# Last shift group of the first CIN layer built by SBUF-to-SBUF row DMAs instead of a selection matmul, with the rotation of the replication banks, the lookahead and the small MLP buffers adjusted to match

A Trainium2 kernel in raw Bass, reviewed for correctness before it was run.

## The reference

~~~python
import numpy as np
import jax
import jax.numpy as jnp
def _softmax(x, axis=-1):
    return jax.nn.softmax(x, axis=axis)
def _gelu(x):
    return jax.nn.gelu(x, approximate=True)
def _silu(x):
    return jax.nn.silu(x)
def _sigmoid(x):
    return jax.nn.sigmoid(x)
def _layernorm(x, axis=-1, eps=1e-05):
    m = jnp.mean(x, axis=axis, keepdims=True)
    v = jnp.var(x, axis=axis, keepdims=True)
    return (x - m) / jnp.sqrt(v + eps)
def _scatter_add(tgt, idx, src, axis=0):
    return tgt.at[idx].add(src)
def _segment_sum(src, seg, n):
    return jax.ops.segment_sum(src, seg, n)
kernel_name = 'mk_dlrm_tower_d1_rec_r8_f91a1b'
def setup_inputs(seed: int=0):
    np.random.seed(seed)
    _w = jnp.asarray
    def _rec_inputs():
        import jax
        import jax.numpy as jnp
        _tk = jax.random.key(seed)
        dense_ctx = jax.random.normal(jax.random.fold_in(_tk, 190), (2048, 16), jnp.float32)
        ids = jnp.stack([jax.random.randint(jax.random.fold_in(_tk, 200 + f), (2048,), 0, v, jnp.int32) for f, v in enumerate([1000, 1000, 125000, 12500, 12500, 1000, 125000, 12500, 125000, 12500, 1000, 1250, 125000, 125000, 1000, 12500, 125000, 1000, 1250, 1250, 125000, 125000, 12500, 12500, 1000, 1000, 125000, 1250, 125000, 125000, 12500, 12500, 1000, 125000, 1000, 125000, 12500, 1000, 12500])], axis=1)
        tbl_0 = 0.05 * jax.random.normal(jax.random.fold_in(_tk, 500 + 0), (1000, 16), jnp.float32)
        tbl_1 = 0.05 * jax.random.normal(jax.random.fold_in(_tk, 500 + 1), (1000, 16), jnp.float32)
        tbl_2 = 0.05 * jax.random.normal(jax.random.fold_in(_tk, 500 + 2), (125000, 16), jnp.float32)
        tbl_3 = 0.05 * jax.random.normal(jax.random.fold_in(_tk, 500 + 3), (12500, 16), jnp.float32)
        tbl_4 = 0.05 * jax.random.normal(jax.random.fold_in(_tk, 500 + 4), (12500, 16), jnp.float32)
        tbl_5 = 0.05 * jax.random.normal(jax.random.fold_in(_tk, 500 + 5), (1000, 16), jnp.float32)
        tbl_6 = 0.05 * jax.random.normal(jax.random.fold_in(_tk, 500 + 6), (125000, 16), jnp.float32)
        tbl_7 = 0.05 * jax.random.normal(jax.random.fold_in(_tk, 500 + 7), (12500, 16), jnp.float32)
        tbl_8 = 0.05 * jax.random.normal(jax.random.fold_in(_tk, 500 + 8), (125000, 16), jnp.float32)
        tbl_9 = 0.05 * jax.random.normal(jax.random.fold_in(_tk, 500 + 9), (12500, 16), jnp.float32)
        tbl_10 = 0.05 * jax.random.normal(jax.random.fold_in(_tk, 500 + 10), (1000, 16), jnp.float32)
        tbl_11 = 0.05 * jax.random.normal(jax.random.fold_in(_tk, 500 + 11), (1250, 16), jnp.float32)
        tbl_12 = 0.05 * jax.random.normal(jax.random.fold_in(_tk, 500 + 12), (125000, 16), jnp.float32)
        tbl_13 = 0.05 * jax.random.normal(jax.random.fold_in(_tk, 500 + 13), (125000, 16), jnp.float32)
        tbl_14 = 0.05 * jax.random.normal(jax.random.fold_in(_tk, 500 + 14), (1000, 16), jnp.float32)
        tbl_15 = 0.05 * jax.random.normal(jax.random.fold_in(_tk, 500 + 15), (12500, 16), jnp.float32)
        tbl_16 = 0.05 * jax.random.normal(jax.random.fold_in(_tk, 500 + 16), (125000, 16), jnp.float32)
        tbl_17 = 0.05 * jax.random.normal(jax.random.fold_in(_tk, 500 + 17), (1000, 16), jnp.float32)
        tbl_18 = 0.05 * jax.random.normal(jax.random.fold_in(_tk, 500 + 18), (1250, 16), jnp.float32)
        tbl_19 = 0.05 * jax.random.normal(jax.random.fold_in(_tk, 500 + 19), (1250, 16), jnp.float32)
        tbl_20 = 0.05 * jax.random.normal(jax.random.fold_in(_tk, 500 + 20), (125000, 16), jnp.float32)
        tbl_21 = 0.05 * jax.random.normal(jax.random.fold_in(_tk, 500 + 21), (125000, 16), jnp.float32)
        tbl_22 = 0.05 * jax.random.normal(jax.random.fold_in(_tk, 500 + 22), (12500, 16), jnp.float32)
        tbl_23 = 0.05 * jax.random.normal(jax.random.fold_in(_tk, 500 + 23), (12500, 16), jnp.float32)
        tbl_24 = 0.05 * jax.random.normal(jax.random.fold_in(_tk, 500 + 24), (1000, 16), jnp.float32)
        tbl_25 = 0.05 * jax.random.normal(jax.random.fold_in(_tk, 500 + 25), (1000, 16), jnp.float32)
        tbl_26 = 0.05 * jax.random.normal(jax.random.fold_in(_tk, 500 + 26), (125000, 16), jnp.float32)
        tbl_27 = 0.05 * jax.random.normal(jax.random.fold_in(_tk, 500 + 27), (1250, 16), jnp.float32)
        tbl_28 = 0.05 * jax.random.normal(jax.random.fold_in(_tk, 500 + 28), (125000, 16), jnp.float32)
        tbl_29 = 0.05 * jax.random.normal(jax.random.fold_in(_tk, 500 + 29), (125000, 16), jnp.float32)
        tbl_30 = 0.05 * jax.random.normal(jax.random.fold_in(_tk, 500 + 30), (12500, 16), jnp.float32)
        tbl_31 = 0.05 * jax.random.normal(jax.random.fold_in(_tk, 500 + 31), (12500, 16), jnp.float32)
        tbl_32 = 0.05 * jax.random.normal(jax.random.fold_in(_tk, 500 + 32), (1000, 16), jnp.float32)
        tbl_33 = 0.05 * jax.random.normal(jax.random.fold_in(_tk, 500 + 33), (125000, 16), jnp.float32)
        tbl_34 = 0.05 * jax.random.normal(jax.random.fold_in(_tk, 500 + 34), (1000, 16), jnp.float32)
        tbl_35 = 0.05 * jax.random.normal(jax.random.fold_in(_tk, 500 + 35), (125000, 16), jnp.float32)
        tbl_36 = 0.05 * jax.random.normal(jax.random.fold_in(_tk, 500 + 36), (12500, 16), jnp.float32)
        tbl_37 = 0.05 * jax.random.normal(jax.random.fold_in(_tk, 500 + 37), (1000, 16), jnp.float32)
        tbl_38 = 0.05 * jax.random.normal(jax.random.fold_in(_tk, 500 + 38), (12500, 16), jnp.float32)
        _rk = jax.random.fold_in(_tk, 7)
        W_top1 = 0.0606339 * jax.random.normal(jax.random.fold_in(_tk, 801), (272, 512), jnp.float32)
        W_top2 = 0.0441942 * jax.random.normal(jax.random.fold_in(_tk, 802), (512, 256), jnp.float32)
        W_top3 = 0.0625 * jax.random.normal(jax.random.fold_in(_tk, 803), (256, 1), jnp.float32)
        b_top1 = jnp.zeros((512,), jnp.float32)
        b_top2 = jnp.zeros((256,), jnp.float32)
        return (dense_ctx, ids, tbl_0, tbl_1, tbl_2, tbl_3, tbl_4, tbl_5, tbl_6, tbl_7, tbl_8, tbl_9, tbl_10, tbl_11, tbl_12, tbl_13, tbl_14, tbl_15, tbl_16, tbl_17, tbl_18, tbl_19, tbl_20, tbl_21, tbl_22, tbl_23, tbl_24, tbl_25, tbl_26, tbl_27, tbl_28, tbl_29, tbl_30, tbl_31, tbl_32, tbl_33, tbl_34, tbl_35, tbl_36, tbl_37, tbl_38, W_top1, b_top1, W_top2, b_top2, W_top3)
    dense_ctx, ids, tbl_0, tbl_1, tbl_2, tbl_3, tbl_4, tbl_5, tbl_6, tbl_7, tbl_8, tbl_9, tbl_10, tbl_11, tbl_12, tbl_13, tbl_14, tbl_15, tbl_16, tbl_17, tbl_18, tbl_19, tbl_20, tbl_21, tbl_22, tbl_23, tbl_24, tbl_25, tbl_26, tbl_27, tbl_28, tbl_29, tbl_30, tbl_31, tbl_32, tbl_33, tbl_34, tbl_35, tbl_36, tbl_37, tbl_38, W_top1, b_top1, W_top2, b_top2, W_top3 = _rec_inputs()
    def _L0_rec_setup():
        import jax, jax.numpy as jnp
        import numpy as np
        NUM_FIELD = 39
        CIN_SIZE = [128, 128]
        EMBED_DIM = 16
        BATCH = 256
        key = jax.random.key(seed)
        k1, k2, k3 = jax.random.split(key, 3)
        x_emb = jax.random.normal(k1, (BATCH, NUM_FIELD, EMBED_DIM), dtype=jnp.float32)
        W0 = jax.random.normal(k2, (CIN_SIZE[0], NUM_FIELD * NUM_FIELD), dtype=jnp.float32) * 0.02
        W1 = jax.random.normal(k3, (CIN_SIZE[1], CIN_SIZE[0] * NUM_FIELD), dtype=jnp.float32) * 0.02
        return {'x_emb': x_emb, 'W0': W0, 'W1': W1}
    _L0_rec_all = _L0_rec_setup()
    _L0_rec_in = {k: v for k, v in _L0_rec_all.items() if k in ('W0', 'W1')}
    del _L0_rec_all
    return {'dense_ctx': dense_ctx, 'ids': ids, 'tbl_0': tbl_0, 'tbl_1': tbl_1, 'tbl_2': tbl_2, 'tbl_3': tbl_3, 'tbl_4': tbl_4, 'tbl_5': tbl_5, 'tbl_6': tbl_6, 'tbl_7': tbl_7, 'tbl_8': tbl_8, 'tbl_9': tbl_9, 'tbl_10': tbl_10, 'tbl_11': tbl_11, 'tbl_12': tbl_12, 'tbl_13': tbl_13, 'tbl_14': tbl_14, 'tbl_15': tbl_15, 'tbl_16': tbl_16, 'tbl_17': tbl_17, 'tbl_18': tbl_18, 'tbl_19': tbl_19, 'tbl_20': tbl_20, 'tbl_21': tbl_21, 'tbl_22': tbl_22, 'tbl_23': tbl_23, 'tbl_24': tbl_24, 'tbl_25': tbl_25, 'tbl_26': tbl_26, 'tbl_27': tbl_27, 'tbl_28': tbl_28, 'tbl_29': tbl_29, 'tbl_30': tbl_30, 'tbl_31': tbl_31, 'tbl_32': tbl_32, 'tbl_33': tbl_33, 'tbl_34': tbl_34, 'tbl_35': tbl_35, 'tbl_36': tbl_36, 'tbl_37': tbl_37, 'tbl_38': tbl_38, 'W_top1': W_top1, 'b_top1': b_top1, 'W_top2': W_top2, 'b_top2': b_top2, 'W_top3': W_top3, 'L0_rec_W0': _L0_rec_in['W0'], 'L0_rec_W1': _L0_rec_in['W1']}
def reference(dense_ctx, ids, tbl_0, tbl_1, tbl_2, tbl_3, tbl_4, tbl_5, tbl_6, tbl_7, tbl_8, tbl_9, tbl_10, tbl_11, tbl_12, tbl_13, tbl_14, tbl_15, tbl_16, tbl_17, tbl_18, tbl_19, tbl_20, tbl_21, tbl_22, tbl_23, tbl_24, tbl_25, tbl_26, tbl_27, tbl_28, tbl_29, tbl_30, tbl_31, tbl_32, tbl_33, tbl_34, tbl_35, tbl_36, tbl_37, tbl_38, W_top1, b_top1, W_top2, b_top2, W_top3, L0_rec_W0, L0_rec_W1):
    import jax
    import jax.numpy as jnp
    def _L0_rec_ref(x_emb, W0, W1):
        import jax, jax.numpy as jnp
        import numpy as np
        NUM_FIELD = 39
        CIN_SIZE = [128, 128]
        EMBED_DIM = 16
        BATCH = 256
        B, F, D = x_emb.shape
        x = x_emb
        outs = []
        for W in (W0, W1):
            last = x.shape[1]
            inter = (x[:, :, None, :] * x_emb[:, None, :, :]).reshape(B, last * F, D)
            x = jnp.einsum('bid,hi->bhd', inter, W)
            outs.append(x.sum(axis=-1))
        return jnp.concatenate(outs, axis=-1)
    e = jnp.stack([tbl_0[ids[:, 0]], tbl_1[ids[:, 1]], tbl_2[ids[:, 2]], tbl_3[ids[:, 3]], tbl_4[ids[:, 4]], tbl_5[ids[:, 5]], tbl_6[ids[:, 6]], tbl_7[ids[:, 7]], tbl_8[ids[:, 8]], tbl_9[ids[:, 9]], tbl_10[ids[:, 10]], tbl_11[ids[:, 11]], tbl_12[ids[:, 12]], tbl_13[ids[:, 13]], tbl_14[ids[:, 14]], tbl_15[ids[:, 15]], tbl_16[ids[:, 16]], tbl_17[ids[:, 17]], tbl_18[ids[:, 18]], tbl_19[ids[:, 19]], tbl_20[ids[:, 20]], tbl_21[ids[:, 21]], tbl_22[ids[:, 22]], tbl_23[ids[:, 23]], tbl_24[ids[:, 24]], tbl_25[ids[:, 25]], tbl_26[ids[:, 26]], tbl_27[ids[:, 27]], tbl_28[ids[:, 28]], tbl_29[ids[:, 29]], tbl_30[ids[:, 30]], tbl_31[ids[:, 31]], tbl_32[ids[:, 32]], tbl_33[ids[:, 33]], tbl_34[ids[:, 34]], tbl_35[ids[:, 35]], tbl_36[ids[:, 36]], tbl_37[ids[:, 37]], tbl_38[ids[:, 38]]], axis=1)
    z = _L0_rec_ref(e, L0_rec_W0, L0_rec_W1)
    z = z.reshape(z.shape[0], -1)
    h = jnp.concatenate([z, dense_ctx], axis=1)
    h = jnp.maximum(h @ W_top1 + b_top1, 0.0)
    h = jnp.maximum(h @ W_top2 + b_top2, 0.0)
    y = h @ W_top3
    return y
_drawn_inputs = setup_inputs
def setup_inputs(seed=0):
    import zlib
    import numpy as np
    out = dict(_drawn_inputs(seed))
    spreads = {'b_top1': (0.0, 0.1), 'b_top2': (0.0, 0.1)}
    factors = {'tbl_0': 8.0,
     'tbl_1': 8.0,
     'tbl_2': 8.0,
     'tbl_3': 8.0,
     'tbl_4': 8.0,
     'tbl_5': 8.0,
     'tbl_6': 8.0,
     'tbl_7': 8.0,
     'tbl_8': 8.0,
     'tbl_9': 8.0,
     'tbl_10': 8.0,
     'tbl_11': 8.0,
     'tbl_12': 8.0,
     'tbl_13': 8.0,
     'tbl_14': 8.0,
     'tbl_15': 8.0,
     'tbl_16': 8.0,
     'tbl_17': 8.0,
     'tbl_18': 8.0,
     'tbl_19': 8.0,
     'tbl_20': 8.0,
     'tbl_21': 8.0,
     'tbl_22': 8.0,
     'tbl_23': 8.0,
     'tbl_24': 8.0,
     'tbl_25': 8.0,
     'tbl_26': 8.0,
     'tbl_27': 8.0,
     'tbl_28': 8.0,
     'tbl_29': 8.0,
     'tbl_30': 8.0,
     'tbl_31': 8.0,
     'tbl_32': 8.0,
     'tbl_33': 8.0,
     'tbl_34': 8.0,
     'tbl_35': 8.0,
     'tbl_36': 8.0,
     'tbl_37': 8.0,
     'tbl_38': 8.0,
     'L0_rec_W1': 8.0}
    for name, (base, spread) in spreads.items():
        noise = np.random.default_rng([zlib.crc32(name.encode()), seed]).standard_normal(out[name].shape)
        drawn = base * np.exp(spread * noise) if base else spread * noise
        out[name] = jnp.asarray(drawn.astype(out[name].dtype))
    for name, factor in factors.items():
        out[name] = (out[name] * factor).astype(out[name].dtype)
    return out
~~~

## The kernel before

This version passed the check below.

~~~python
import numpy as np
import concourse.bass as bass
from concourse import mybir
from contextlib import ExitStack
F = 39
D = 16
B = 2048
H = 128
SHIFTS = (F + 1) // 2
PER_TILE = 3
KT = -(-SHIFTS // PER_TILE)
ROWS = PER_TILE * F
TB = 128
TILES = B // TB
CB = 32
COLS = CB * D
CPT = TB // CB
TPI = 2
CPI = CPT * TPI
NB = TB * TPI
ITERS = B // NB
Q = COLS // 128
QB = CB // Q
FO = F + 1
ET = 4
DPB = D // ET
H1, H2 = 512, 256
M1, M2 = H1 // 128, H2 // 128
ET_STEPS = ((2, 3), (2, 4), (2, 5), (2, 6))
MLP1_STEPS = ((6, 0), (6, 1), (6, 2), (6, 4), (6, 5), (6, 6))
MLP2_STEPS = ((7, 1), (7, 2), (7, 3), (7, 4))
MLP3_STEP = (7, 6)
LO_RING = 2
RING = 4
REPS = KT + 1
REP_BANKS = 3
LAYER1 = ((0, 2, 1, 1, 1, 1, 1),) + 3 * ((2, 1, 1, 1, 1, 1, 1),) + ((2, 2, 1, 1, 1, 1, 0),)
def after(engine, semaphore, value):
    if isinstance(value, int) and value <= 0:
        return
    engine.wait_ge(semaphore, value)
def rows_of(k):
    return min(PER_TILE, SHIFTS - k * PER_TILE) * F
def fields_at(c, k):
    if not 1 <= c <= len(LAYER1):
        return range(0)
    first = sum(map(sum, LAYER1[:c - 1])) + sum(LAYER1[c - 1][:k])
    return range(first, first + LAYER1[c - 1][k])
def rep_bank(c, item):
    n = c * REPS + item
    return n % REP_BANKS if n + 1 < CPI * REPS else (n - 2) % REP_BANKS
def rep_before(c, item):
    bank, back = rep_bank(c, item), 0
    while True:
        item -= 1
        if item < 0:
            item, c, back = KT, (c - 1) % CPI, back + 1
        if rep_bank(c, item) == bank:
            return back, item
def chunk_after(it, c):
    return (it, c + 1) if c + 1 < CPI else (it + 1, 0)
def chunk_before(it, c):
    return (it, c - 1) if c else (it - 1, CPI - 1)
def cin_tower(nc, dense_t, ids, tables, w_top1, b_top1, w_top2, b_top2, w_top3, w0, w1,
              select, identity, e_scratch, out):
    f32, f32r, i32 = mybir.dt.float32, mybir.dt.float32r, mybir.dt.int32
    ALU = mybir.AluOpType
    ACT = mybir.ActivationFunctionType
    ctx = ExitStack()
    with ctx:
        def sb(name, shape, dt=f32):
            return ctx.enter_context(nc.sbuf_tensor(name, shape, dt))
        def ps(name, shape, dt=f32):
            return ctx.enter_context(nc.psum_tensor(name, shape, dt))
        def sem(name):
            return ctx.enter_context(nc.semaphore(name))
        SELECTED = ROWS + SHIFTS * F
        select_r = sb("select_r", [2 * FO, SELECTED], f32r)
        ident = sb("ident", [128, 128])
        w0_hi = sb("w0_hi", [ROWS, KT, H], f32r)
        w0_lo = sb("w0_lo", [ROWS, KT, H], f32r)
        w1T = sb("w1T", [H, F, H])
        wt1_cin = sb("wt1_cin", [128, 2, H1])
        wt1_dense = sb("wt1_dense", [D, H1])
        wt2 = sb("wt2", [128, M1, H2])
        wt3 = sb("wt3", [128, M2])
        bias1 = sb("bias1", [128, M1])
        bias2 = sb("bias2", [128, M2])
        ids_sb = [sb(f"ids_sb{n}", [128, F], i32) for n in range(2)]
        e_rows = [sb(f"e_rows{n}", [128, F * D]) for n in range(2)]
        e_parts = sb("e_parts", [128, D, 2, FO])
        eT = [sb(f"eT{n}", [2 * FO, TB, D], f32r) for n in range(2)]
        e3 = [sb(f"e3_{n}", [ROWS, COLS]) for n in range(2)]
        products = sb("products", [ROWS, RING, COLS])
        product_hi = sb("product_hi", [ROWS, RING, COLS], f32r)
        product_lo = sb("product_lo", [ROWS, LO_RING, COLS], f32r)
        x1 = sb("x1", [H, COLS])
        x1T_hi = sb("x1T_hi", [128, Q, H], f32r)
        x1T_lo = sb("x1T_lo", [128, Q, H], f32r)
        e_diag = [sb(f"e_diag{n}", [128, QB, Q, 2, FO], f32r) for n in range(2)]
        G = sb("G", [H, FO, 2 * NB])
        staging = G[:, :, :].rearrange("p f b -> p (f b)")
        w0_both = staging[0:ROWS, 0:2 * KT * H].rearrange("p (a k h) -> p a k h", a=2, k=KT)
        w0_sum = w0_both[:, 0, :, :]
        select_f = staging[0:2 * FO, 2 * KT * H:2 * KT * H + SELECTED]
        z2 = sb("z2", [H, NB])
        dense_now = sb("dense_now", [D, NB])
        h1 = sb("h1", [128, M1, NB])
        h2 = sb("h2", [128, M2, NB])
        y = sb("y", [1, NB])
        rep_ps = [ps(f"rep_ps{n}", [128, COLS]) for n in range(REP_BANKS)]
        x1_ps = ps("x1_ps", [H, COLS])
        aux_ps = ps("aux_ps", [128, 512])
        g_ps = [ps(f"g_ps{n}", [128, QB * FO]) for n in range(2)]
        mlp_ps = ps("mlp_ps", [128, 2, NB])
        consts_loaded = sem("consts_loaded")
        w0_loaded = sem("w0_loaded")
        w1_loaded = sem("w1_loaded")
        dense_loaded = sem("dense_loaded")
        mlp_loaded = sem("mlp_loaded")
        select_ready = sem("select_ready")
        w0_step = sem("w0_step")
        w0_split = sem("w0_split")
        ids_loaded = [sem(f"ids_loaded{n}") for n in range(2)]
        gathered = [sem(f"gathered{n}") for n in range(2)]
        tiles_begun = sem("tiles_begun")
        e_hi_ready = sem("e_hi_ready")
        split_done = sem("split_done")
        eT_in_ps = sem("eT_in_ps")
        eT_ready = sem("eT_ready")
        e3_in_ps = sem("e3_in_ps")
        e3_ready = sem("e3_ready")
        rep_in_ps = sem("rep_in_ps")
        product_ready = sem("product_ready")
        hi_ready = sem("hi_ready")
        lo_ready = sem("lo_ready")
        contracted = sem("contracted")
        x1_ready = sem("x1_ready")
        e_stored = sem("e_stored")
        e_diag_ready = [sem(f"e_diag_ready{n}") for n in range(2)]
        x1T_in_ps = sem("x1T_in_ps")
        x1T_hi_ready = sem("x1T_hi_ready")
        x1T_lo_ready = sem("x1T_lo_ready")
        g_in_ps = sem("g_in_ps")
        e_diag_free = sem("e_diag_free")
        g_ready = sem("g_ready")
        z2_in_ps = sem("z2_in_ps")
        z2_ready = sem("z2_ready")
        h1_in_ps = sem("h1_in_ps")
        h1_ready = sem("h1_ready")
        h2_in_ps = sem("h2_in_ps")
        h2_ready = sem("h2_ready")
        y_in_ps = sem("y_in_ps")
        y_ready = sem("y_ready")
        y_stored = sem("y_stored")
        block = ctx.enter_context(nc.Block())
        @block.sync
        def _(sp):
            for slot in range(TPI):
                sp.dma_start(ids_sb[slot][:, :], ids[slot * TB:(slot + 1) * TB, :]).then_inc(ids_loaded[slot], 16)
            sp.dma_start(ident[:, :], identity).then_inc(consts_loaded, 16)
            sp.dma_start(select_f, select).then_inc(consts_loaded, 16)
            sp.dma_start(w0_both, w0).then_inc(w0_loaded, 16)
            sp.dma_start(w1T[:, :, :], w1).then_inc(w1_loaded, 16)
            sp.dma_start(wt1_cin[:, :, :], w_top1[0:2 * H, :].rearrange("(k p) n -> p k n", p=128)).then_inc(mlp_loaded, 16)
            sp.dma_start(wt1_dense[:, :], w_top1[2 * H:2 * H + D, :]).then_inc(mlp_loaded, 16)
            sp.dma_start(wt2[:, :, :], w_top2.rearrange("(k p) n -> p k n", p=128)).then_inc(mlp_loaded, 16)
            sp.dma_start(wt3[:, :], w_top3).then_inc(mlp_loaded, 16)
            sp.dma_start(bias1[:, :], b_top1).then_inc(mlp_loaded, 16)
            sp.dma_start(bias2[:, :], b_top2).then_inc(mlp_loaded, 16)
            def store_parts(t, first_row):
                sp.wait_ge(split_done, t + 1)
                sp.dma_start(e_scratch[bass.ds(first_row, TB), :, :], e_parts[:, :, :, :].rearrange("b d q f -> b d (q f)")).then_inc(e_stored, 16)
            def spread(it, c):
                g = it * CPI + c
                if isinstance(it, int) and g == 0:
                    sp.wait_ge(e_stored, 16)
                sp.wait_ge(e_diag_free, g + 1)
                rows = e_scratch[bass.ds(it * NB + c * CB, CB), :, :].rearrange("(q b) d x -> b d q x", b=QB)
                for b in range(QB):
                    sp.dma_start(e_diag[c % 2][b * D:(b + 1) * D, b, :, :, :].rearrange("p q a f -> p q (a f)").bitcast(f32),
                                 rows[b]).then_inc(e_diag_ready[c % 2], 16)
            def load_dense(it):
                after(sp, h1_in_ps, 2 * it)
                sp.dma_start(dense_now[:, :], dense_t[:, bass.ds(it * NB, NB)]).then_inc(dense_loaded, 16)
            def store_y(it):
                sp.wait_ge(y_ready, it + 1)
                sp.dma_start(out.rearrange("b o -> o b")[:, bass.ds(it * NB, NB)], y[:, :]).then_inc(y_stored, 16)
            def body(it, first=False, final=False):
                for c in range(CPI):
                    spread(it, c)
                    if c % CPT == 1 and not (final and c >= CPT):
                        store_parts(it * TPI + c // CPT + 1, it * NB + (c // CPT + 1) * TB)
                    if c == 2 and not first:
                        load_dense(it - 1)
                    if c % CPT == 0 and not final:
                        slot = c // CPT
                        sp.wait_ge(gathered[slot], (it + 1) * (16 * F))
                        sp.dma_start(ids_sb[slot][:, :], ids[bass.ds((it + 1) * NB + slot * TB, TB), :]).then_inc(ids_loaded[slot], 16)
                if not first:
                    store_y(it - 1)
            store_parts(0, 0)
            body(0, first=True)
            with sp.Fori(1, ITERS - 1) as it:
                body(it)
            body(ITERS - 1, final=True)
            load_dense(ITERS - 1)
            store_y(ITERS - 1)
            sp.wait_ge(y_stored, 16 * ITERS)
        @block.gpsimd
        def _(pool):
            def body(it):
                for slot in range(TPI):
                    pool.wait_ge(ids_loaded[slot], it * 16 + 16)
                    after(pool, split_done, (it - 1) * TPI + slot + 1)
                    pool.sem_inc(tiles_begun, 1)
                    for f in range(F):
                        nc.gpsimd.indirect_dma_start(
                            out=e_rows[slot][:, f * D:(f + 1) * D], out_offset=None, in_=tables[f],
                            in_offset=bass.IndirectOffsetOnAxis(ap=ids_sb[slot][:, f:f + 1], axis=0),
                        ).then_inc(gathered[slot], 16)
            body(0)
            with pool.Fori(1, ITERS) as it:
                body(it)
        @block.tensor
        def _(pe):
            def columns(c):
                return eT[c // CPT][:, :, :].rearrange("r b d -> r (b d)")[:, c % CPT * COLS:(c % CPT + 1) * COLS]
            def transpose_e(t, n):
                pe.wait_ge(split_done, t + 1)
                after(pe, eT_ready, t * ET + n)
                for m in range(DPB):
                    last = nc.tensor.transpose(aux_ps[0:2 * FO, m * TB:(m + 1) * TB],
                                               e_parts[:, n * DPB + m, :, :].rearrange("b q f -> b (q f)"), ident[:, :])
                last.then_inc(eT_in_ps, 1)
            def replicate(it, c, item):
                g = it * CPI + c
                if item == 0 and c % CPT == 0:
                    pe.wait_ge(eT_ready, (it * TPI + c // CPT + 1) * ET)
                back, before = rep_before(c, item)
                if before == 0:
                    after(pe, e3_ready, g - back + 1)
                else:
                    after(pe, product_ready, (g - back) * KT + before)
                bank = rep_ps[rep_bank(c, item)]
                if item == 0:
                    nc.tensor.matmul(bank[0:ROWS, :], select_r[:, 0:ROWS], columns(c), start=True, stop=True).then_inc(e3_in_ps, 1)
                else:
                    rows, at = rows_of(item - 1), item * ROWS
                    nc.tensor.matmul(bank[0:rows, :], select_r[:, at:at + rows], columns(c), start=True, stop=True).then_inc(rep_in_ps, 1)
            def contract(it, c, k):
                g = it * CPI + c
                if k == 0:
                    after(pe, x1_ready, g)
                pe.wait_ge(hi_ready, g * KT + k + 1)
                rows, slot = rows_of(k), (c * KT + k) % RING
                nc.tensor.matmul(x1_ps[:, :], w0_hi[0:rows, k, :], product_hi[0:rows, slot, :], start=(k == 0), stop=False)
                nc.tensor.matmul(x1_ps[:, :], w0_lo[0:rows, k, :], product_hi[0:rows, slot, :], start=False, stop=False)
                pe.wait_ge(lo_ready, g * KT + k + 1)
                last = nc.tensor.matmul(x1_ps[:, :], w0_hi[0:rows, k, :], product_lo[0:rows, (c * KT + k) % LO_RING, :],
                                        start=False, stop=(k == KT - 1))
                last.then_inc(contracted, 1)
            def transpose_x1(it, c, final=False):
                g = it * CPI + c
                pe.wait_ge(x1_ready, g + 1)
                after(pe, x1T_lo_ready, g)
                if (c % CPT, 0) == (2, 0) and not final:
                    pe.wait_ge(eT_ready, (it * TPI + c // CPT + 2) * ET)
                for q in range(Q):
                    last = nc.tensor.transpose(aux_ps[:, q * 128:(q + 1) * 128], x1[:, q * 128:(q + 1) * 128], ident[:, :])
                last.then_inc(x1T_in_ps, 1)
            def make_g(it, c, q, final=False):
                g = it * CPI + c
                if q == 0:
                    pe.wait_ge(x1T_hi_ready, g + 1)
                    pe.wait_ge(x1T_lo_ready, g + 1)
                    pe.wait_ge(e_diag_ready[c % 2], (it * (CPI // 2) + c // 2 + 1) * (16 * QB))
                after(pe, g_ready, Q * g + q - 1)
                if q == Q - 1 and c % CPT == 2 and not final:
                    pe.wait_ge(e_stored, (it * TPI + c // CPT + 2) * 16)
                for n, (x, part) in enumerate(((x1T_hi, 0), (x1T_hi, 1), (x1T_lo, 0))):
                    last = nc.tensor.matmul(g_ps[q % 2][:, :], x[:, q, :], e_diag[c % 2][:, :, q, part, :],
                                            start=(n == 0), stop=(n == 2))
                last.then_inc(e_diag_free if q == Q - 1 else g_in_ps, 1)
            def layer1(it, fields):
                for j in fields:
                    if j == 0:
                        pe.wait_ge(g_ready, Q * CPI * (it + 1))
                        after(pe, y_ready, it)
                    last = nc.tensor.matmul(mlp_ps[:, 0, :], w1T[:, j, :], G[:, j, bass.ds(it % 2 * NB, NB)],
                                            start=(j == 0), stop=(j == F - 1))
                    if j == F - 1:
                        last.then_inc(z2_in_ps, 1)
            def mlp1(it, third):
                if third == 0:
                    pe.wait_ge(z2_ready, it + 1)
                    pe.wait_ge(dense_loaded, 16 * (it + 1))
                if third == 3:
                    pe.wait_ge(h1_ready, it * M1 + 2)
                operands = ((wt1_cin[:, 0, :], G[:, F, bass.ds(it % 2 * NB, NB)]), (wt1_dense[:, :], dense_now[:, :]),
                            (wt1_cin[:, 1, :], z2[:, :]))
                for n in (2 * third, 2 * third + 1):
                    m, part = n // 3, n % 3
                    weights, x = operands[part]
                    last = nc.tensor.matmul(mlp_ps[:, m % 2, :], weights[:, m * 128:(m + 1) * 128], x,
                                            start=(part == 0), stop=(part == 2))
                if third % 3 == 2:
                    last.then_inc(h1_in_ps, 1)
            def mlp2(it, quarter):
                if quarter == 0:
                    pe.wait_ge(h1_ready, (it + 1) * M1)
                for n in (2 * quarter, 2 * quarter + 1):
                    m, k = n // M1, n % M1
                    last = nc.tensor.matmul(mlp_ps[:, m, :], wt2[:, k, m * 128:(m + 1) * 128], h1[:, k, :],
                                            start=(k == 0), stop=(k == M1 - 1))
                if quarter == 3:
                    last.then_inc(h2_in_ps, 1)
            def mlp3(it):
                pe.wait_ge(h2_ready, (it + 1) * M2)
                for k in range(M2):
                    last = nc.tensor.matmul(mlp_ps[0:1, 0, :], wt3[:, k:k + 1], h2[:, k, :], start=(k == 0), stop=(k == M2 - 1))
                last.then_inc(y_in_ps, 1)
            def chunk(it, c, first=False, final=False):
                has_last = not (first and c == 0)
                has_next = not (final and c == CPI - 1)
                next_tile = it * TPI + c // CPT + 1
                makes_eT = not (final and c >= CPT)
                last = chunk_before(it, c)
                for k in range(KT):
                    for item in ((k + 5, k + 6) if k == KT - 1 else (k + 5,)):
                        if item < REPS:
                            replicate(it, c, item)
                        elif has_next:
                            replicate(*chunk_after(it, c), item - REPS)
                    if makes_eT and (c % CPT, k) in ET_STEPS:
                        if (c % CPT, k) == ET_STEPS[0]:
                            after(pe, x1T_lo_ready, it * CPI + c)
                        transpose_e(next_tile, ET_STEPS.index((c % CPT, k)))
                    if has_last:
                        if k == 1:
                            transpose_x1(*last, final and c >= CPT)
                        if k >= KT - Q:
                            make_g(*last, k - (KT - Q), final and c >= CPT)
                    if not first:
                        layer1(it - 1, fields_at(c, k))
                        if (c, k) in MLP1_STEPS:
                            mlp1(it - 1, MLP1_STEPS.index((c, k)))
                        if (c, k) in MLP2_STEPS:
                            mlp2(it - 1, MLP2_STEPS.index((c, k)))
                        if (c, k) == MLP3_STEP:
                            mlp3(it - 1)
                    contract(it, c, k)
            pe.wait_ge(consts_loaded, 32)
            for n in range(ET):
                transpose_e(0, n)
            pe.wait_ge(select_ready, 1)
            pe.wait_ge(w0_split, 2)
            for item in range(5):
                replicate(0, 0, item)
            for c in range(CPI):
                chunk(0, c, first=True)
            pe.wait_ge(w1_loaded, 16)
            pe.wait_ge(mlp_loaded, 6 * 16)
            with pe.Fori(1, ITERS - 1) as it:
                for c in range(CPI):
                    chunk(it, c)
            end = ITERS - 1
            for c in range(CPI):
                chunk(end, c, final=True)
            transpose_x1(end, CPI - 1)
            for q in range(Q):
                make_g(end, CPI - 1, q)
            layer1(end, range(F))
            for n in range(len(MLP1_STEPS)):
                mlp1(end, n)
            for n in range(len(MLP2_STEPS)):
                mlp2(end, n)
            mlp3(end)
        @block.scalar
        def _(act):
            def copy_eT(slot, t, n):
                act.wait_ge(eT_in_ps, t * ET + n + 1)
                nc.scalar.copy(eT[slot][:, :, n * DPB:(n + 1) * DPB].rearrange("r b d -> r d b"),
                               aux_ps[0:2 * FO, :].rearrange("r (d b) -> r d b", b=TB)).then_inc(eT_ready, 1)
            def copy_e3(it, c):
                act.wait_ge(e3_in_ps, it * CPI + c + 1)
                nc.scalar.copy(e3[c % 2][:, :], rep_ps[rep_bank(c, 0)][0:ROWS, :]).then_inc(e3_ready, 1)
            def round_product(it, c, k):
                g = it * CPI + c
                act.wait_ge(product_ready, g * KT + k + 1)
                after(act, contracted, g * KT + k + 1 - RING)
                n, rows = c * KT + k, rows_of(k)
                nc.scalar.copy(product_hi[0:rows, n % RING, :], products[0:rows, n % RING, :]).then_inc(hi_ready, 1)
            def copy_x1(it, c):
                act.wait_ge(contracted, (it * CPI + c + 1) * KT)
                nc.scalar.copy(x1[:, :], x1_ps[:, :]).then_inc(x1_ready, 1)
            def round_x1T(it, c):
                act.wait_ge(x1T_in_ps, it * CPI + c + 1)
                nc.scalar.copy(x1T_hi[:, :, :].rearrange("p q i -> p (q i)"), aux_ps[:, :]).then_inc(x1T_hi_ready, 1)
            def copy_g(it, c, q):
                if q == Q - 1:
                    act.wait_ge(e_diag_free, it * CPI + c + 3)
                else:
                    act.wait_ge(g_in_ps, (it * CPI + c) * (Q - 1) + q + 1)
                nc.scalar.copy(G[:, :, bass.ds(it % 2 * NB + c * CB + q * QB, QB)].rearrange("i f b -> i b f"),
                               g_ps[q % 2][:, :].rearrange("i (b f) -> i b f", f=FO)).then_inc(g_ready, 1)
            def copy_z2(it):
                act.wait_ge(z2_in_ps, it + 1)
                nc.scalar.copy(z2[:, :], mlp_ps[:, 0, :]).then_inc(z2_ready, 1)
            def relu1(it, pair):
                act.wait_ge(h1_in_ps, it * 2 + pair + 1)
                for m in (2 * pair, 2 * pair + 1):
                    nc.scalar.activation(h1[:, m, :], mlp_ps[:, m % 2, :], ACT.Relu, bias=bias1[:, m:m + 1]).then_inc(h1_ready, 1)
            def relu2(it):
                act.wait_ge(h2_in_ps, it + 1)
                for m in range(M2):
                    nc.scalar.activation(h2[:, m, :], mlp_ps[:, m, :], ACT.Relu, bias=bias2[:, m:m + 1]).then_inc(h2_ready, 1)
            def copy_y(it):
                act.wait_ge(y_in_ps, it + 1)
                after(act, y_stored, 16 * it)
                nc.scalar.copy(y[:, :], mlp_ps[0:1, 0, :]).then_inc(y_ready, 1)
            def chunk(it, c, first=False, final=False):
                has_last = not (first and c == 0)
                has_next = not (final and c == CPI - 1)
                next_tile = it * TPI + c // CPT + 1
                makes_eT = not (final and c >= CPT)
                last = chunk_before(it, c)
                for k in range(KT):
                    if k + 1 < KT:
                        round_product(it, c, k + 1)
                    elif has_next:
                        round_product(*chunk_after(it, c), 0)
                    if k == 0 and has_last:
                        copy_x1(*last)
                    if k == KT - 4 and has_next:
                        copy_e3(*chunk_after(it, c))
                    c1, k1 = (c, k - 1) if k else (c - 1, KT - 1)
                    if makes_eT and (c % CPT, k) in ET_STEPS:
                        copy_eT((c // CPT + 1) % TPI, next_tile, ET_STEPS.index((c % CPT, k)))
                    if k > KT - Q and has_last:
                        copy_g(*last, k1 - (KT - Q))
                    if k == 0 and not (first and c <= 1):
                        copy_g(*chunk_before(*last), Q - 1)
                    if not first and c1 >= 0:
                        if len(fields_at(c1, k1)) and fields_at(c1, k1)[-1] == F - 1:
                            copy_z2(it - 1)
                        if (c1, k1) in MLP1_STEPS[2::3]:
                            relu1(it - 1, MLP1_STEPS[2::3].index((c1, k1)))
                        if (c1, k1) == MLP2_STEPS[-1]:
                            relu2(it - 1)
                    if k == 1 and has_last:
                        round_x1T(*last)
                    if (c, k) == MLP3_STEP and not first:
                        copy_y(it - 1)
            for n in range(ET):
                copy_eT(0, 0, n)
            act.wait_ge(mlp_loaded, 6 * 16)
            copy_e3(0, 0)
            round_product(0, 0, 0)
            for c in range(CPI):
                chunk(0, c, first=True)
            with act.Fori(1, ITERS - 1) as it:
                for c in range(CPI):
                    chunk(it, c)
            end = ITERS - 1
            for c in range(CPI):
                chunk(end, c, final=True)
            copy_x1(end, CPI - 1)
            copy_g(end, CPI - 2, Q - 1)
            round_x1T(end, CPI - 1)
            for q in range(Q):
                copy_g(end, CPI - 1, q)
            copy_z2(end)
            for pair in range(M1 // 2):
                relu1(end, pair)
            relu2(end)
            copy_y(end)
        @block.vector
        def _(dve):
            dve.wait_ge(consts_loaded, 32)
            nc.vector.tensor_copy(select_r[:, :], select_f).then_inc(select_ready, 1)
            for n in range(2):
                nc.vector.memset(e_diag[n][:, :, :, :, :].bitcast(f32), 0.0).then_inc(e_diag_free, 1)
            nc.vector.memset(e_parts[:, :, 0, F], 1.0)
            nc.vector.memset(e_parts[:, :, 1, F], 0.0)
            dve.wait_ge(w0_loaded, 16)
            nc.vector.memset(w0_both[0:F, 1, 0, :], 0.0).then_inc(w0_step, 1)
            dve.wait_ge(w0_step, 1)
            nc.vector.tensor_tensor(w0_sum, w0_sum, w0_both[:, 1, :, :], ALU.add).then_inc(w0_step, 1)
            dve.wait_ge(w0_step, 2)
            nc.vector.tensor_copy(w0_hi[:, :, :], w0_sum).then_inc(w0_split, 1)
            dve.wait_ge(w0_split, 1)
            nc.vector.tensor_tensor(w0_lo[:, :, :], w0_sum, w0_hi[:, :, :].bitcast(f32), ALU.subtract).then_inc(w0_split, 1)
            def split_hi(t, it, slot):
                dve.wait_ge(gathered[slot], (it + 1) * (16 * F))
                after(dve, eT_in_ps, ET * t)
                after(dve, e_stored, 16 * t)
                nc.vector.tensor_copy(e_parts[:, :, 0, 0:F].bitcast(f32r),
                                      e_rows[slot][:, :].rearrange("b (f d) -> b d f", d=D)).then_inc(e_hi_ready, 1)
            def split_lo(t, slot):
                dve.wait_ge(e_hi_ready, t + 1)
                nc.vector.tensor_tensor(e_parts[:, :, 1, 0:F], e_rows[slot][:, :].rearrange("b (f d) -> b d f", d=D),
                                        e_parts[:, :, 0, 0:F], ALU.subtract).then_inc(split_done, 1)
            def multiply(it, c, k):
                g = it * CPI + c
                n, rows = c * KT + k, rows_of(k)
                if k == 0:
                    dve.wait_ge(e3_ready, g + 1)
                dve.wait_ge(rep_in_ps, g * KT + k + 1)
                nc.vector.tensor_tensor(products[0:rows, n % RING, :], rep_ps[rep_bank(c, k + 1)][0:rows, :],
                                        e3[c % 2][0:rows, :], ALU.mult).then_inc(product_ready, 1)
            def lower_part(it, c, k):
                g = it * CPI + c
                n, rows = c * KT + k, rows_of(k)
                dve.wait_ge(hi_ready, g * KT + k + 1)
                after(dve, contracted, g * KT + k + 1 - LO_RING)
                nc.vector.tensor_tensor(product_lo[0:rows, n % LO_RING, :], products[0:rows, n % RING, :],
                                        product_hi[0:rows, n % RING, :].bitcast(f32), ALU.subtract).then_inc(lo_ready, 1)
            def lower_x1T(it, c):
                dve.wait_ge(x1T_hi_ready, it * CPI + c + 1)
                nc.vector.tensor_tensor(x1T_lo[:, :, :].rearrange("p q i -> p (q i)"), aux_ps[:, :],
                                        x1T_hi[:, :, :].rearrange("p q i -> p (q i)").bitcast(f32),
                                        ALU.subtract).then_inc(x1T_lo_ready, 1)
            def chunk(it, c, first=False, final=False):
                has_last = not (first and c == 0)
                has_next = not (final and c == CPI - 1)
                last = chunk_before(it, c)
                for k in range(KT):
                    if k + 1 < KT:
                        multiply(it, c, k + 1)
                    elif has_next:
                        multiply(*chunk_after(it, c), 0)
                    lower_part(it, c, k)
                    if k == 2 and has_last:
                        lower_x1T(*last)
                    if c == 1 and k == 4:
                        split_hi(it * TPI + 1, it, 1)
                    if c == 1 and k == 6:
                        split_lo(it * TPI + 1, 1)
                    if c == CPT + 1 and k == 4 and not final:
                        split_hi(it * TPI + 2, it + 1, 0)
                    if c == CPT + 1 and k == 6 and not final:
                        split_lo(it * TPI + 2, 0)
            split_hi(0, 0, 0)
            split_lo(0, 0)
            multiply(0, 0, 0)
            for c in range(CPI):
                chunk(0, c, first=True)
            with dve.Fori(1, ITERS - 1) as it:
                for c in range(CPI):
                    chunk(it, c)
            end = ITERS - 1
            for c in range(CPI):
                chunk(end, c, final=True)
            lower_x1T(end, CPI - 1)
_INS = ["dense_ctx", "ids"] + [f"tbl_{f}" for f in range(F)] + [
    "W_top1", "b_top1", "W_top2", "b_top2", "W_top3", "L0_rec_W0", "L0_rec_W1"]
def _constants():
    copies = np.zeros((2, FO, ROWS + SHIFTS * F), np.float32)
    for j in range(F):
        for s in range(PER_TILE):
            copies[:, j, s * F + j] = 1.0
        for s in range(SHIFTS):
            copies[:, (j + s) % F, ROWS + s * F + j] = 1.0
    return {"select": copies.reshape(2 * FO, -1), "identity": np.eye(128, dtype=np.float32)}
def kernel(**inputs):
    import concourse.bacc as _bacc
    from concourse.bass_utils import run_bass_kernel_spmd as _run
    nc = _bacc.Bacc("TRN2", target_bir_lowering=False, num_devices=1)
    arrays, aps = {}, {}
    given = {name: np.ascontiguousarray(inputs[name]) for name in _INS}
    given.update(_constants())
    w0 = given["L0_rec_W0"].reshape(H, F, F)
    j = np.tile(np.arange(F), KT * PER_TILE)
    k = (j + np.repeat(np.arange(KT * PER_TILE), F)) % F
    both = np.stack([w0[:, j, k], w0[:, k, j]])
    given["L0_rec_W0"] = np.ascontiguousarray(both.reshape(2, H, KT, ROWS).transpose(3, 0, 2, 1))
    given["L0_rec_W1"] = np.ascontiguousarray(given["L0_rec_W1"].reshape(H, H, F).transpose(1, 2, 0))
    given["dense_ctx"] = np.ascontiguousarray(given["dense_ctx"].T)
    for name in ("b_top1", "b_top2", "W_top3"):
        given[name] = np.ascontiguousarray(given[name].reshape(-1, 128).T)
    for name, a in given.items():
        arrays[f"in_{name}_dram"] = a
        aps[name] = nc.dram_tensor(f"in_{name}_dram", a.shape, mybir.dt.from_np(a.dtype), kind="ExternalInput").ap()
    out = nc.dram_tensor("out_0_dram", (B, 1), mybir.dt.float32, kind="ExternalOutput").ap()
    e_scratch = nc.dram_tensor("e_scratch", (B, D, 2 * FO), mybir.dt.float32, kind="Internal").ap()
    cin_tower(nc, aps["dense_ctx"], aps["ids"], [aps[f"tbl_{f}"] for f in range(F)], aps["W_top1"], aps["b_top1"],
              aps["W_top2"], aps["b_top2"], aps["W_top3"], aps["L0_rec_W0"], aps["L0_rec_W1"],
              aps["select"], aps["identity"], e_scratch, out)
    r = _run(nc, [arrays], core_ids=[0])
    return r.results[0]["out_0_dram"]
~~~

## The change

The seventh product of each chunk needs field copies rotated by 18 and 19. Those rows already sit in `e3`, which holds the fields three times over, so two DMAs on the sync queue copy them into a double-buffered `shifted` tile and the TensorEngine does one selection matmul fewer per chunk. With `REPS = KT` there are seven bank uses per chunk, one replicate per step with a lookahead of five, and a plain modulo rotation of the three PSUM banks. `z2` and `y` move into `h2[:, 1, :]` to free SBUF for the new tiles.

~~~diff
--- before.py
+++ after.py
@@ -31,10 +31,11 @@
 MLP2_STEPS = ((7, 1), (7, 2), (7, 3), (7, 4))
 MLP3_STEP = (7, 6)
 LO_RING = 2
 RING = 4
-REPS = KT + 1
+REPS = KT
 REP_BANKS = 3
+AHEAD = 5
 LAYER1 = ((0, 2, 1, 1, 1, 1, 1),) + 3 * ((2, 1, 1, 1, 1, 1, 1),) + ((2, 2, 1, 1, 1, 1, 0),)
 def after(engine, semaphore, value):
     if isinstance(value, int) and value <= 0:
         return
@@ -46,16 +47,15 @@
         return range(0)
     first = sum(map(sum, LAYER1[:c - 1])) + sum(LAYER1[c - 1][:k])
     return range(first, first + LAYER1[c - 1][k])
 def rep_bank(c, item):
-    n = c * REPS + item
-    return n % REP_BANKS if n + 1 < CPI * REPS else (n - 2) % REP_BANKS
+    return (c * REPS + item) % REP_BANKS
 def rep_before(c, item):
     bank, back = rep_bank(c, item), 0
     while True:
         item -= 1
         if item < 0:
-            item, c, back = KT, (c - 1) % CPI, back + 1
+            item, c, back = REPS - 1, (c - 1) % CPI, back + 1
         if rep_bank(c, item) == bank:
             return back, item
 def chunk_after(it, c):
     return (it, c + 1) if c + 1 < CPI else (it + 1, 0)
@@ -90,8 +90,9 @@
         e_rows = [sb(f"e_rows{n}", [128, F * D]) for n in range(2)]
         e_parts = sb("e_parts", [128, D, 2, FO])
         eT = [sb(f"eT{n}", [2 * FO, TB, D], f32r) for n in range(2)]
         e3 = [sb(f"e3_{n}", [ROWS, COLS]) for n in range(2)]
+        shifted = [sb(f"shifted{n}", [rows_of(KT - 1), COLS]) for n in range(2)]
         products = sb("products", [ROWS, RING, COLS])
         product_hi = sb("product_hi", [ROWS, RING, COLS], f32r)
         product_lo = sb("product_lo", [ROWS, LO_RING, COLS], f32r)
         x1 = sb("x1", [H, COLS])
@@ -102,13 +103,13 @@
         staging = G[:, :, :].rearrange("p f b -> p (f b)")
         w0_both = staging[0:ROWS, 0:2 * KT * H].rearrange("p (a k h) -> p a k h", a=2, k=KT)
         w0_sum = w0_both[:, 0, :, :]
         select_f = staging[0:2 * FO, 2 * KT * H:2 * KT * H + SELECTED]
-        z2 = sb("z2", [H, NB])
         dense_now = sb("dense_now", [D, NB])
         h1 = sb("h1", [128, M1, NB])
         h2 = sb("h2", [128, M2, NB])
-        y = sb("y", [1, NB])
+        z2 = h2[:, 1, :]
+        y = h2[0:1, 1, :]
         rep_ps = [ps(f"rep_ps{n}", [128, COLS]) for n in range(REP_BANKS)]
         x1_ps = ps("x1_ps", [H, COLS])
         aux_ps = ps("aux_ps", [128, 512])
         g_ps = [ps(f"g_ps{n}", [128, QB * FO]) for n in range(2)]
@@ -130,8 +131,9 @@
         eT_ready = sem("eT_ready")
         e3_in_ps = sem("e3_in_ps")
         e3_ready = sem("e3_ready")
         rep_in_ps = sem("rep_in_ps")
+        shifted_ready = [sem(f"shifted_ready{n}") for n in range(2)]
         product_ready = sem("product_ready")
         hi_ready = sem("hi_ready")
         lo_ready = sem("lo_ready")
         contracted = sem("contracted")
@@ -179,16 +181,22 @@
                 rows = e_scratch[bass.ds(it * NB + c * CB, CB), :, :].rearrange("(q b) d x -> b d q x", b=QB)
                 for b in range(QB):
                     sp.dma_start(e_diag[c % 2][b * D:(b + 1) * D, b, :, :, :].rearrange("p q a f -> p q (a f)").bitcast(f32),
                                  rows[b]).then_inc(e_diag_ready[c % 2], 16)
+            def shift_rows(it, c):
+                sp.wait_ge(e3_ready, it * CPI + c + 1)
+                for n in range(rows_of(KT - 1) // F):
+                    shift = (KT - 1) * PER_TILE + n
+                    sp.dma_start(shifted[c % 2][n * F:(n + 1) * F, :], e3[c % 2][shift:shift + F, :]).then_inc(shifted_ready[c % 2], 16)
             def load_dense(it):
                 after(sp, h1_in_ps, 2 * it)
                 sp.dma_start(dense_now[:, :], dense_t[:, bass.ds(it * NB, NB)]).then_inc(dense_loaded, 16)
             def store_y(it):
                 sp.wait_ge(y_ready, it + 1)
                 sp.dma_start(out.rearrange("b o -> o b")[:, bass.ds(it * NB, NB)], y[:, :]).then_inc(y_stored, 16)
             def body(it, first=False, final=False):
                 for c in range(CPI):
+                    shift_rows(it, c)
                     spread(it, c)
                     if c % CPT == 1 and not (final and c >= CPT):
                         store_parts(it * TPI + c // CPT + 1, it * NB + (c // CPT + 1) * TB)
                     if c == 2 and not first:
@@ -326,13 +334,12 @@
                 next_tile = it * TPI + c // CPT + 1
                 makes_eT = not (final and c >= CPT)
                 last = chunk_before(it, c)
                 for k in range(KT):
-                    for item in ((k + 5, k + 6) if k == KT - 1 else (k + 5,)):
-                        if item < REPS:
-                            replicate(it, c, item)
-                        elif has_next:
-                            replicate(*chunk_after(it, c), item - REPS)
+                    if k + AHEAD < REPS:
+                        replicate(it, c, k + AHEAD)
+                    elif has_next:
+                        replicate(*chunk_after(it, c), k + AHEAD - REPS)
                     if makes_eT and (c % CPT, k) in ET_STEPS:
                         if (c % CPT, k) == ET_STEPS[0]:
                             after(pe, x1T_lo_ready, it * CPI + c)
                         transpose_e(next_tile, ET_STEPS.index((c % CPT, k)))
@@ -354,9 +361,9 @@
             for n in range(ET):
                 transpose_e(0, n)
             pe.wait_ge(select_ready, 1)
             pe.wait_ge(w0_split, 2)
-            for item in range(5):
+            for item in range(AHEAD):
                 replicate(0, 0, item)
             for c in range(CPI):
                 chunk(0, c, first=True)
             pe.wait_ge(w1_loaded, 16)
@@ -404,8 +411,9 @@
                     act.wait_ge(g_in_ps, (it * CPI + c) * (Q - 1) + q + 1)
                 nc.scalar.copy(G[:, :, bass.ds(it % 2 * NB + c * CB + q * QB, QB)].rearrange("i f b -> i b f"),
                                g_ps[q % 2][:, :].rearrange("i (b f) -> i b f", f=FO)).then_inc(g_ready, 1)
             def copy_z2(it):
+                after(act, y_stored, 16 * it)
                 act.wait_ge(z2_in_ps, it + 1)
                 nc.scalar.copy(z2[:, :], mlp_ps[:, 0, :]).then_inc(z2_ready, 1)
             def relu1(it, pair):
                 act.wait_ge(h1_in_ps, it * 2 + pair + 1)
@@ -416,9 +424,8 @@
                 for m in range(M2):
                     nc.scalar.activation(h2[:, m, :], mlp_ps[:, m, :], ACT.Relu, bias=bias2[:, m:m + 1]).then_inc(h2_ready, 1)
             def copy_y(it):
                 act.wait_ge(y_in_ps, it + 1)
-                after(act, y_stored, 16 * it)
                 nc.scalar.copy(y[:, :], mlp_ps[0:1, 0, :]).then_inc(y_ready, 1)
             def chunk(it, c, first=False, final=False):
                 has_last = not (first and c == 0)
                 has_next = not (final and c == CPI - 1)
@@ -431,9 +438,9 @@
                     elif has_next:
                         round_product(*chunk_after(it, c), 0)
                     if k == 0 and has_last:
                         copy_x1(*last)
-                    if k == KT - 4 and has_next:
+                    if k == REPS - AHEAD and has_next:
                         copy_e3(*chunk_after(it, c))
                     c1, k1 = (c, k - 1) if k else (c - 1, KT - 1)
                     if makes_eT and (c % CPT, k) in ET_STEPS:
                         copy_eT((c // CPT + 1) % TPI, next_tile, ET_STEPS.index((c % CPT, k)))
@@ -505,10 +512,15 @@
                 g = it * CPI + c
                 n, rows = c * KT + k, rows_of(k)
                 if k == 0:
                     dve.wait_ge(e3_ready, g + 1)
-                dve.wait_ge(rep_in_ps, g * KT + k + 1)
-                nc.vector.tensor_tensor(products[0:rows, n % RING, :], rep_ps[rep_bank(c, k + 1)][0:rows, :],
+                if k < KT - 1:
+                    dve.wait_ge(rep_in_ps, g * (KT - 1) + k + 1)
+                    x = rep_ps[rep_bank(c, k + 1)]
+                else:
+                    dve.wait_ge(shifted_ready[c % 2], (it * (CPI // 2) + c // 2 + 1) * (16 * rows // F))
+                    x = shifted[c % 2]
+                nc.vector.tensor_tensor(products[0:rows, n % RING, :], x[0:rows, :],
                                         e3[c % 2][0:rows, :], ALU.mult).then_inc(product_ready, 1)
             def lower_part(it, c, k):
                 g = it * CPI + c
                 n, rows = c * KT + k, rows_of(k)
~~~

## The check

The check is the build for the chip, then a run in the instruction-level simulator with its race detector on. The run must end, and the outputs must be finite and agree with the reference within bounds. The ways it can end:

A. it passes
B. a data race: two accesses to the same memory (SBUF, PSUM or DRAM) that nothing orders, a PSUM bank conflict among them
C. a semaphore race: a wait that different increments can meet, or an increment or clear that is not ordered with a wait and can change what the wait sees
D. deadlock or hang: instructions wait on each other for ever, whether the build finds the cycle, the simulator stops, or the run times out
E. NaN or inf turns up in an output or on the way
F. wrong values: finite, but they differ from the reference by more than the check allows
G. a read of memory that was never written or still holds another tile's data, or an access out of bounds
H. the build refuses the kernel: no space, an operand or instruction that the hardware rules do not allow, or a check of the builder such as low-precision accumulation
I. the chip stops the program with an error

## The review, before the run

**Indices.** `rows_of(6)` is 78, so n is 0 and 1 and the shifts are 18 and 19. Row `s*39+j` of `e3` holds field j, so `e3[18:57]` is field (j+18)%39 and `e3[19:58]` is field (j+19)%39. Both lie inside 117 rows. The two DMAs fill rows 0:78, which is all that `x[0:rows, :]` reads. `e3` is the fp32 copy of the same hi+lo sum, so the values match the old path.

**`shifted_ready`.** Each chunk adds 2×16 to the semaphore of its parity. The wait is `(it*4 + c//2 + 1) * (16*78//39)`, that is 32 per chunk, and ends at 1024. Chunk g+2 cannot add early. Its `shift_rows` waits on `e3_ready`, and `copy_e3(g+2)` follows `round_product(g+1, 3)`. That waits for product (g+1)·7+4, which is after DVE passed its wait in `multiply(g, 6)`.

**Reuse of `shifted` and `e3`.** The same chain orders the DMA write into `shifted[c%2]` after its last DVE read. It also orders `copy_e3(g+2)` after the DMA read of `e3[c%2]`, since DVE waited for that DMA.

**PSUM banks.** 56 uses per iteration leave the last item in bank 55%3=1, and the next iteration restarts at bank 0.
- `rep_before(0,0)` gives (1,5), a wait for `multiply(7,4)`.
- Item 1 gives (1,6), a wait for `multiply(7,5)`; item 2 gives (1,4).
- Elsewhere the distance is three, and item 3 waits on `e3_ready`.
- `rep_in_ps` rises six per chunk, matching `g * (KT - 1) + k + 1`.

**Deadlock at the boundary.** PE at (7,2) waits for `multiply(7,4)`. DVE needs `lower_part(7,2)` first, which needs contract (7,0) and `round_product(7,2)`. It also needs `lower_x1T`, which needs ACT step 1. All precede PE step 2. PE at (7,3) needs `lower_part(7,3)`, which needs contract (7,1) and the round that ACT issues before `copy_e3`. PE (c,6) needs `multiply(next,0)`, behind `multiply(c,6)` and its DMA.

**SP order.** `spread(g)` waits for `make_g(g-2)`, in chunk g-1. `store_parts` waits for DVE (1,6) or (5,6), and the next `shift_rows` is needed only at step 5 of the following chunk. `store_y(it-1)` waits for ACT (7,6), before chunk 0 step 5 of the next iteration. No wait points forward.

**Moved `copy_e3`.** PE issues the next item 0 at k=2 and ACT copies at `REPS - AHEAD` = 2. `eT` for the next tile is finished in chunks 2 and 6, before steps (3,2) and (7,2).

**`z2`, `y` and `h2` in one place.**
- `copy_z2(it)` waits `y_stored` ≥ 16·it, so the previous y has left.
- `relu2` overwrites z2 after `h2_in_ps`, and PE issues mlp2 after mlp1.
- `copy_y` waits `y_in_ps`, after mlp3 has read `h2`.
- In the tail, `copy_z2(7)` needs 112, which `store_y(6)` in the last body supplies.

**Operands.** DMAs may start at partitions 18, 19 and 39. Both DVE inputs start at partition 0. PSUM still uses eight banks.

**Least trusted: SBUF space.** My per-partition sum is 210,652 bytes before. Two `shifted` tiles add 4,096, and `z2` and `y` give back 2,048, so it is 212,700 after. The Trainium skill's SBUF page gives about 208 KiB usable. Rounding each tensor to 32 bytes adds 100, and to 64 bytes lands about on the limit. Coarser padding or more reserved constants would make the build refuse. Keeping `y` separate would have gone over, which suggests the layout was fitted to this limit.

Chances: A 81%, B 4%, C 1%, D 3%, E 0.5%, F 1.5%, G 0.5%, H 8%, I 0.5%.

Forecast: A.

## The result

The version passed the check.

## An earlier try

An earlier version of this change failed with a data race:

~~~text
RaceCondition: Single-core race (core 0)
WRITE(h2) without proper synchronization with prior op READ(h2) that updates y_stored to 112, but this WRITE only waited on y_stored >= 96. The prior op is SDMA packets on HWDGE queue of SP (qSPDynamicHW) engines 0 (#695 on engine 0).
Prior Instruction I-713 :  SP DMACopy wait:S[y_ready]>=7 out=[dt.float32@out_0_dram_set+1536:[[256, 1], [1, 256]]] in=[dt.float32@h2_set+256:[[512, 1], [1, 256]]] queue=qSPDynamicHW mode=Copy oob_is_err=True cce_op=AluOpType.bypass single_packet=False ant_dge_precooked=True  update:S[y_stored]+=16
Current Instruction I-5376 : ACT TensorCopy wait:S[z2_in_ps]>=8 out=[dt.float32@h2_set+256:[[512, 128], [1, 256]]] in=[dt.float32@mlp_ps_set:[[512, 128], [1, 256]]]  update:S[z2_ready]++1
~~~

From that version to this one:

~~~diff
--- before.py
+++ after.py
@@ -412,6 +412,7 @@
                 nc.scalar.copy(G[:, :, bass.ds(it % 2 * NB + c * CB + q * QB, QB)].rearrange("i f b -> i b f"),
                                g_ps[q % 2][:, :].rearrange("i (b f) -> i b f", f=FO)).then_inc(g_ready, 1)
             def copy_z2(it):
+                after(act, y_stored, 16 * it)
                 act.wait_ge(z2_in_ps, it + 1)
                 nc.scalar.copy(z2[:, :], mlp_ps[:, 0, :]).then_inc(z2_ready, 1)
             def relu1(it, pair):
@@ -424,7 +425,6 @@
                     nc.scalar.activation(h2[:, m, :], mlp_ps[:, m, :], ACT.Relu, bias=bias2[:, m:m + 1]).then_inc(h2_ready, 1)
             def copy_y(it):
                 act.wait_ge(y_in_ps, it + 1)
-                after(act, y_stored, 16 * it)
                 nc.scalar.copy(y[:, :], mlp_ps[0:1, 0, :]).then_inc(y_ready, 1)
             def chunk(it, c, first=False, final=False):
                 has_last = not (first and c == 0)
~~~

## Which parts matter

Each of these was run through the same check:

- the change without its part at lines 183 to 334 (from `def load_dense(it):`) of the kernel before: deadlocked ("DeadlockException: Deadlock detected! / simulate(): machine quiescent with 20 timeline(s) still parked — deadlock: /   core 0 I-1024: parked on SemWait { wait: SyncWait { sync_type: semaphore, id: 109, ant_name: Some("ids_loaded1"), wait_mode: sem_ge_reg, wait_value: None, wait_reg: Some("Pool_tmp_894") }, receive_overhead_ns: 8 }")
- the change without its part at lines 420 to 510 (from `after(act, y_stored, 16 * it)`) of the kernel before: failed with a data race ("PsumBankConflict: PSUM bank conflict (core 0): DVE READ(rep_ps1) and the earlier Activation READ(rep_ps1) both use PSUM bank 1, partitions 0-31, and nothing orders them: the earlier instruction is Activation instruction #11 and engine DVE is only synchronized with Activation instructions through #10. Two engines may not access one 2048-byte PSUM bank within the same 32-partition quadrant at the same time, reads included and whether or not their bytes overlap (here partitions 0-116 on Activation and 0-77 on DVE): the bank is one single-ported RAM per part")

## Why

**z2, y and h2 share one slot.** `z2 = h2[:, 1, :]` and `y = h2[0:1, 1, :]` put three values in one place.

- The earlier try shows the sharpest edge. Its `copy_z2` waited only for `z2_in_ps>=8`, which is `it` = 7. The DMA with `S[y_ready]>=7` is `store_y(6)`, and it may still be reading row 0 of that slot and raises `y_stored` to 112. ACT's last wait was 96, from `copy_y(6)`.
- In this version `copy_z2` begins with `after(act, y_stored, 16 * it)`, so `copy_z2(7)` waits for 112.
- `copy_y` may drop its own wait, because it follows `copy_z2` of the same trip on ACT.
- `relu2` overwrites z2 only after `h2_in_ps`, which PE raises after mlp1. `copy_y` waits for `y_in_ps`, after mlp3 has read `h2`.
- There is no cycle. In code order `store_y(6)` closes SP's last `body`, needing only `y_ready` 7, and ACT gives that in its last `chunk(end, 7)`, before the tail's `copy_z2(end)`.

**The product fed by DMA.**

- With the part at lines 420 to 510 left out, DVE's multiply at k = 6 again reads `rep_ps[rep_bank(c, k + 1)]`. For chunk 0 that is bank 7%3 = 1, where the next chunk's item 0 sits.
- That run also puts `copy_e3` back at `KT - 4`, step 3. Counting ACT from 1 then gives four `copy_eT`, `copy_e3(0,0)`, `round_product` 0 to 4 as #6 to #10, then `copy_e3(0,1)` as #11. That is the named conflict: 117 partitions on ACT against 78 on DVE, with DVE synchronized through #10.
- Here `x = shifted[c % 2]` keeps this product's read out of that bank.

**Counts.**

- Two DMAs per chunk add 32 to the semaphore of its parity, and the wait asks for 32 per chunk. `rep_in_ps` rises by six, matching `g * (KT - 1) + k + 1`.
- The Trainium skill's page "DMA: Bandwidth & Descriptors" warns that a later DMA's early increments can fill a shared semaphore. Chunk g+2 cannot do so here. Its `shift_rows` waits for `copy_e3(g+2)`, which follows `round_product(g+1, 3)`, hence DVE's `multiply(g, 6)`. The same chain protects `e3` and `shifted` on reuse.

**The sync queue.**

- With the part at lines 183 to 334 left out, nothing raises `shifted_ready`. By the code, DVE stops at `multiply(0, 0, 6)` in step 5 of chunk 0.
- `split_lo(1, 1)` stands later in DVE's code, in chunk 1. SP therefore stops at `store_parts(1)`, before the load of ids slot 1 at c = 4 on which the Pool engine was found parked. The message shows only that last waiter. The run also restored the old PE loop, so it does not test the two apart.
- Position matters too. `shift_rows(it, c)` opens each step of `body`. After `store_parts` at c = 1, it would wait behind `split_lo` (DVE step 6), while DVE needs its rows at step 5. That would be a deadlock (not run).

**Bank rotation.** `item, c, back = REPS - 1, ...` starts the search at a real item. Had `KT` stayed, a phantom item 7 of chunk 0 would match `replicate(0, 1, 0)` in bank 1. PE would then wait at step 2 for `multiply(0, 0, 6)`. That stands after `lower_part(0, 0, 4)`, which needs `contract(0, 0, 2)`, and PE issues that after the same replicate (not run).

**Not settled.** The earlier try was reported only at the last trip. DMAs that follow `store_y` in loop trips may order the earlier ones, but nothing shown confirms it. The build accepted the SBUF layout, and the remaining margin is not printed. No run tested the bank rotation or the moved `copy_e3` alone.

## On a chip

The pass shows ordering and values in the simulator, but not whether the two extra DMAs per chunk arrive before DVE needs them at step 5; if they are late, DVE waits on `shifted_ready`. The Trainium skill's SBUF page gives each DMA a roughly fixed cost of about 2 µs. No chip run or timing of this kernel is shown.

## The review in hindsight

The forecast of A was right. The step that decided it was the section on `z2`, `y` and `h2`: "`copy_z2(it)` waits `y_stored` ≥ 16·it, so the previous y has left". Its tail count of 112 supplied by `store_y(6)` is the very wait whose absence failed the earlier try.

The `shifted_ready` section was equally concrete. It counted 32 per chunk and followed the chain that keeps chunk g+2 from adding early, rather than trusting the double buffer.

The place it trusted least was SBUF space, which the build accepted. Its 212,700-byte sum is neither confirmed nor refuted beyond that. The runs put the real danger in the shared slot and in the pairing of the DMA with the new multiply.

One remark was right but brief: the SP order was called free of forward waits without saying why `shift_rows` must stand before `store_parts`. At c = 1 that position is what avoids a cycle.

## What to carry to other kernels

When a small buffer is moved into the space of another, list every reader of the old contents, DMA stores included, and put the wait before the first new writer. Here `copy_z2` needed the wait that `copy_y` had, and the last trip alone was enough to expose it. When an operand's producer changes from one engine to a DMA, change the producer, the consumer's source and all counts together: leaving out either side gave a deadlock or a PSUM bank conflict.
